# A change to a kernel

A Trainium2 kernel in raw Bass. Each change is traced through the code before it is run; then its result is given, and at the end why.

## The inputs

The reference program's inputs, by name, type and shape:

~~~text
x: float32 [12500, 16]
src: int32 [400000]
dst: int32 [400000]
edge_attr_8: float32 [400000, 8]
node_vec1: float32 [12500, 1]
L0_gnn_W1: float32 [16, 96]
L0_gnn_a_src1: float32 [3, 32]
L0_gnn_a_dst1: float32 [3, 32]
L0_gnn_b1: float32 [96]
L0_gnn_W2: float32 [96, 32]
L0_gnn_a_src2: float32 [1, 32]
L0_gnn_a_dst2: float32 [1, 32]
L0_gnn_b2: float32 [32]
L0_gnn_Wf: float32 [32, 16]
L0_gnn_bf: float32 [16]
L1_gnn_W1: float32 [16, 32]
L1_gnn_b1: float32 [32]
L1_gnn_gamma: float32 [32]
L1_gnn_beta: float32 [32]
L1_gnn_W2: float32 [32, 16]
L1_gnn_b2: float32 [16]
L2_gnn_W1: float32 [64, 32]
L2_gnn_b1: float32 [64]
L2_gnn_W2: float32 [16, 64]
L2_gnn_b2: float32 [16]
L3_gnn_W_msg_tp: float32 [16, 8, 16]
L3_gnn_W_msg_lin: float32 [16, 16]
L3_gnn_W_upd_tp: float32 [16, 16, 16]
L3_gnn_W_upd_lin: float32 [16, 16]
~~~

## The kernel

This version passes the check below. Parts that the changes do not touch are left out, as marked.

~~~python
import numpy as np
import concourse.bass as bass
from concourse import mybir
from contextlib import ExitStack
F32 = mybir.dt.float32
BF16 = mybir.dt.bfloat16
F16 = mybir.dt.float16
I32 = mybir.dt.int32
ALU = mybir.AluOpType
ACT = mybir.ActivationFunctionType
AX = mybir.AxisListType
P = 128
N, E = 12500, 400000
LANE = E // P
CH = 125
NCH = LANE // CH
PAIRS = NCH // 2
GRP = 5
NG = CH // GRP
DG = 4
DC = DG * GRP
SG = NG - DG
SC = SG * GRP
LS = NCH * SC
NT = 100
NP = NT * P
XT = 25
FULL, REST = N // P, N % P
D = 16
BE = 4
PC = 40
# ... lines 32 to 37 stand in the diff
C2 = 32
HID = 64
DE = 8
BIG = 1e30
SELU_ALPHA, SELU_SCALE = 1.6732632423543772, 1.0507009873554805
class Chain:
    def __init__(self, eng, sem):
        self.eng, self.sem, self.n, self.base, self.starts = eng, sem, 0, [], []
# ... lines 46 to 60 left out
def over_chunks(eng, body, chain=None, per=0):
    with eng.Fori(0, PAIRS) as j:
        if chain:
            chain.enter(j, 2 * per)
        body(2 * j, 0, j)
        body(2 * j + 1, 1, j)
        if chain:
            chain.leave(PAIRS, 2 * per)
    body(NCH - 1, 0, PAIRS)
# ... lines 70 to 75 left out
class Ctx:
    def __init__(self, nc, stack):
        self.nc, self.stack, self.count = nc, stack, 0
    def sb(self, name, shape, dt=F32):
        return self.stack.enter_context(self.nc.sbuf_tensor(name, shape, dt))[tuple(slice(None) for _ in shape)]
    def ps(self, name, shape, dt=F32):
        return self.stack.enter_context(self.nc.psum_tensor(name, shape, dt))[tuple(slice(None) for _ in shape)]
    def sem(self, name):
        sem = self.stack.enter_context(self.nc.semaphore(name))
        self.stack.callback(self.nc.sync.sem_clear, sem)
        return sem
    def pool_dma_sem(self, name):
        sem = self.stack.enter_context(self.nc.semaphore(name))
# ... lines 89 to 95 left out
def node_linear(k, name, src, w, out, K, M):
    groups = NT // GRP
    with ExitStack() as st:
        c = Ctx(k.nc, st)
        stage = [c.sb(f"{name}_stage{b}", [P, GRP, K]) for b in range(2)]
# ... lines 101 to 103 left out
        staged, transposed, copied, product, evacuated = (
            c.sem(name + s) for s in ("_staged", "_transposed", "_copied", "_product", "_evacuated"))
        with k.nc.Block() as block:
# ... lines 107 to 134 left out
            def _(pe):
                def transpose(n, b):
                    pe.wait_ge(staged, n + 1)
                    pe.nop(nofuse=True)
                    for g in range(GRP):
                        mm = pe.transpose(pT[b][:, g * P:(g + 1) * P], stage[b][:, g, :], k.ident[:, :])
                    mm.then_inc(transposed, 1)
                def multiply(n, b, first=False):
                    pe.wait_ge(copied, n + 1)
                    if not first:
                        pe.wait_ge(evacuated, n - 1)
                    for g in range(GRP):
                        mm = pe.matmul(pO[b][:, g * M:(g + 1) * M], tT[b][:, g * P:(g + 1) * P], w,
                                       start=True, stop=True)
                    mm.then_inc(product, 1)
# ... lines 150 to 210 left out
        stored = c.sem(name + "_stored")
# ... lines 212 to 236 left out
            c.sem(name + s) for s in ("_out", "_in", "_step", "_shifted", "_back"))
        got, sent = c.pool_dma_sem(name + "_got"), c.pool_dma_sem(name + "_sent")
        buf, table = k.lanes[0:P, 0:F], k.carried[0:P + 1, 0:F]
# ... lines 240 to 276 left out
    tab = k.dram(name + "_tab", [NP, 3])
# ... lines 278 to 280 left out
        row = c.sb(name + "_row", [P, 3])
# ... lines 282 to 289 left out
        got, step = c.pool_dma_sem(name + "_got"), c.sem(name + "_step")
# ... lines 291 to 308 left out
def extract(k, name, scans, order, out, F, op):
    with ExitStack() as st:
# ... lines 311 to 313 left out
        staged, joined = ([c.sem(f"{name}_{s}{b}") for b in range(2)] for s in ("staged", "joined"))
        got = [c.pool_dma_sem(f"{name}_got{b}") for b in range(2)]
# ... lines 316 to 346 left out
def spread(k, name, values, F, table, first):
    view = table_view(k, F, E + NP)
    with ExitStack() as st:
# ... lines 350 to 352 left out
        staged = c.sem(name + "_staged")
        sent, got = c.pool_dma_sem(name + "_sent"), c.pool_dma_sem(name + "_got")
        with k.nc.Block() as block:
            @block.gpsimd
            def _(g):
# ... lines 358 to 368 left out
                g.indirect_dma_start(out=first, out_offset=None, in_=table,
                                     in_offset=bass.IndirectOffsetOnAxis(ap=k.first_dst[:, 0:1], axis=0)
                                     ).then_inc(got, 16)
                g.wait_ge(got, 16)
def table_view(k, F, n):
    return k.spread_buf[0:n * F].rearrange("(r f) -> r f", f=F)
def gather_column_loop(g, k, i, j, b, table, G, stage, staged, freed, credit, got, index, count=CH, begun=None):
    g.wait_ge(freed[b], (j + 1) * credit)
    g.tensor_copy(stage[b][:, 0:count], index[:, bass.ds(i * CH, count)]).then_inc(staged[b], 1)
    g.wait_ge(staged[b], j + 1)
    g.nop(nofuse=True)
    for t in range(count):
        if begun and t % GRP == 0:
            g.sem_inc(begun, 1)
        g.indirect_dma_start(out=G[b][:, t, :], out_offset=None, in_=table,
                             in_offset=bass.IndirectOffsetOnAxis(ap=stage[b][:, t:t + 1], axis=0)
                             ).then_inc(got[b], 16)
def setup(k, x, src, dst):
    c = k
    with ExitStack() as st:
# ... lines 389 to 395 left out
        with k.nc.Block() as block:
            @block.sync
            def _(s):
                s.dma_start(c.dst_i[:, :], dst.rearrange("(p c) -> p c", p=P)).then_inc(loaded, 16)
                s.dma_start(c.src_i[:, :], src.rearrange("(p c) -> p c", p=P)).then_inc(loaded, 16)
# ... lines 401 to 413 left out
            def _(g):
                g.iota(iota_i[:, :], pattern=[[1, P]], base=0, channel_multiplier=0).then_inc(step, 1)
                g.iota(part_i[:, :], pattern=[[0, 1]], base=0, channel_multiplier=1).then_inc(step, 1)
            @block.vector
            def _(v):
# ... lines 419 to 425 left out
                ch(v.tensor_scalar(c.ident[:, :], c.iota[:, :], c.part[:, 0:1], None, ALU.is_equal))
                ch(v.tensor_scalar(c.before[:, :], c.iota[:, :], c.part[:, 0:1], None, ALU.is_gt))
                ch(v.memset(c.ones[:, :], 1.0))
                ch(v.tensor_copy(c.ident_b[:, :], c.ident[:, :]))
                ch(v.tensor_scalar(c.ident128_b[:, :], c.ident[:, :], float(P), None, ALU.mult))
                ch(v.memset(c.earlier[:, 0:(GRP - 1) * P], 1.0))
                ch(v.tensor_scalar(c.earlier[:, (GRP - 1) * P:], c.iota[:, :], c.part[:, 0:1], None, ALU.is_lt))
                ch(v.memset(c.node_mask[:, :], 1.0))
                ch(v.memset(c.node_mask[:, FULL + 1:NT], 0.0))
                ch(v.tensor_scalar(c.node_mask[:, FULL:FULL + 1], c.part[:, 0:1], float(REST), None, ALU.is_lt))
                v.wait_ge(loaded, 96)
                ch(v.tensor_tensor(c.keep_d[:, 0:1], c.dst_i[:, 0:1], lane_first[:, :], ALU.is_equal))
                ch(v.tensor_tensor(c.keep_d[:, 1:LANE], c.dst_i[:, 1:LANE], c.dst_i[:, 0:LANE - 1], ALU.is_equal))
# ... lines 439 to 445 stand in the diff
    with ExitStack() as st:
        t = Ctx(k.nc, st).sb(name + "_t", [P, LANE], I32)
        def body(v, ch):
            ch(v.tensor_scalar(t[:, :], src_i[:, :], P - 1, None, ALU.bitwise_and))
            ch(v.tensor_copy(lo[:, :], t[:, :]))
            ch(v.tensor_scalar(t[:, :], src_i[:, :], 7, None, ALU.logical_shift_right))
            ch(v.tensor_copy(hi[:, :], t[:, :]))
        vector_block(k, name, body)
def order_tables(k, name, counts, order, lane_edges):
    with ExitStack() as st:
        c = Ctx(k.nc, st)
        pt = c.ps(name + "_pt", [P, 512])
# ... lines 458 to 470 left out
        with k.nc.Block() as block:
# ... lines 472 to 476 left out
            def _(g):
                g.iota(idx[:, :], pattern=[[P, NT]], base=E, channel_multiplier=1).then_inc(iotad, 1)
# ... lines 479 to 513 left out
def new_order(k, name):
    o = {}
    for f in ("start", "some", "none_neg", "cross", "count"):
        o[f] = k.sb(f"{name}_{f}", [P, NT])
    for f in ("end", "end_lane", "begin"):
        o[f] = k.sb(f"{name}_{f}", [P, NT], I32)
    for f in ("mend_from", "mend_to"):
        o[f] = k.sb(f"{name}_{f}", [P, 1], I32)
    o["whole_row"] = k.dram(f"{name}_whole_row", [1, P])
    return o
def scan_chunk(v, ch, data, keep, carry, F, op=ALU.mult, op1=ALU.add, at=0):
    for f in range(F):
        ch.loose(v.tensor_tensor_scan(data[:, :, at + f], keep, data[:, :, at + f], carry[:, f:f + 1], op, op1))
# ... lines 527 to 533 stand in the diff
    digits_of = ((k.dst_lo, k.dst_hi), (k.src_lo, k.src_hi))
    counts = (k.by_dst["count"], k.by_src["count"], k.src_direct)
    steps, most = histogram_steps()
    made = [sum(4 * -(-n // GRP) for _, n, _ in steps[0:q + 1]) for q in range(len(steps))]
    oh_lo = [[c.sb(f"{name}_oh_lo{o}{b}", [P, most, P], BF16) for b in range(2)] for o in range(2)]
    oh_hi = [[c.sb(f"{name}_oh_hi{o}{b}", [P, most, NT], BF16) for b in range(2)] for o in range(2)]
# ... lines 540 to 546 stand in the diff
        for r in range(SPREAD_PIECES):
            a.dma_start(flat[r], zeros[:, :]).then_inc(zeroed, 16)
        a.wait_ge(zeroed, 16 * SPREAD_PIECES)
    def vector_first(v):
        v.memset(zeros[:, :], 0.0).then_inc(zero_made, 1)
        v.memset(oh_lo[0][0][:, 0:2, :], 0.0).then_inc(cleared, 1)
        v.wait_ge(cleared, 1)
    def vector(v, ch, i, q, b, landed):
        start, n, _ = steps[q]
        v.wait_ge(used, i * len(steps) + q + 1)
        for first in range(0, n, GRP):
            m = min(GRP, n - first)
            part = slice(first, first + m)
            at = bass.ds(i * CH + start + first, m)
            landed(start + first + 1)
            for o, (lo, hi) in enumerate(digits_of):
                v.tensor_tensor(oh_lo[o][b][:, part, :], bc(lo[:, at], [P, m, P], 2),
                                bc(k.iota[:, :], [P, m, P], 1), ALU.is_equal).then_inc(ready, 1)
                v.tensor_tensor(oh_hi[o][b][:, part, :], bc(hi[:, at], [P, m, NT], 2),
                                bc(k.iota[:, 0:NT], [P, m, NT], 1), ALU.is_equal).then_inc(ready, 1)
    def vector_last(v):
        v.wait_ge(used, NCH * len(steps) + 2)
        for o in range(3):
            v.tensor_copy(counts[o][:, :], acc[o][:, 0:NT]).then_inc(counted, 1)
    def tensor_first(pe):
        pe.wait_ge(cleared, 1)
        for o in range(3):
            mm = pe.matmul(acc[o][:, 0:NT], oh_lo[0][0][:, 0, :], oh_lo[0][0][:, 1, 0:NT], start=True, stop=True,
                           skip_group_check=True)
        mm.then_inc(used, 2)
    def tensor(pe, i, q, b):
        start, n, direct = steps[q]
        pe.wait_ge(ready, i * made[-1] + made[q])
        for o in range(2):
            for g in range(n):
                mm = pe.matmul(acc[2 if o and direct else o][:, 0:NT], oh_lo[o][b][:, g, :], oh_hi[o][b][:, g, :],
                               start=False, stop=True, skip_group_check=True)
        mm.then_inc(used, 1)
    return LongSteps(vector, tensor, len(steps), 0, vector_first=vector_first, vector_last=vector_last,
                     tensor_first=tensor_first, scalar=scalar)
class LongSteps:
    def __init__(self, vector, tensor, steps, chained, vector_first=None, vector_last=None, tensor_first=None,
                 scalar=None):
        none = lambda eng: None
        self.vector, self.tensor, self.steps, self.chained = vector, tensor, steps, chained
        self.vector_first, self.vector_last = vector_first or none, vector_last or none
        self.tensor_first, self.scalar = tensor_first or none, scalar or none
    def vector_chunk(self, v, ch, i, b, landed):
        for q in range(self.steps):
            self.vector(v, ch, i, q, (b * self.steps + q) % 2, landed)
    def tensor_chunk(self, pe, i, b):
        for q in range(self.steps):
            self.tensor(pe, i, q, (b * self.steps + q) % 2)
class Side:
    def __init__(self, vector, tensor, steps, ranges, vector_first=None, vector_last=None, tensor_first=None,
                 scalar=None, tensor_rows=None):
        none = lambda eng: None
        self.vector, self.tensor, self.steps, self.ranges = vector, tensor, steps, ranges
# ... lines 605 to 611 stand in the diff
        G = [c.sb(f"{name}_G{b}", [P, CH, F]) for b in range(2)]
        S = [c.sb(f"{name}_S{b}", [P, CH, heads]) for b in range(2)]
        stage = [c.sb(f"{name}_stage{b}", [P, CH], I32) for b in range(2)]
        neg = c.sb(name + "_neg", [P, CH])
        side = side(k, c, name + "h")
        staged = [c.sem(f"{name}_staged{b}") for b in range(2)]
        got = [c.pool_dma_sem(f"{name}_got{b}") for b in range(2)]
# ... lines 619 to 639 stand in the diff
                    ch.wait()
                    v.tensor_copy(carry[:, 0:heads], S[b][:, CH - 1, :]).then_inc(scanned, 1)
                    v.wait_ge(scanned, i + 1)
                over_chunks(v, chunk, ch, 1 + heads + side.chained)
# ... lines 644 to 651 stand in the diff
            @block.sync
# ... lines 653 to 664 stand in the diff
    FX = F - heads
    FO = heads * FX + heads
    with ExitStack() as st:
        c = Ctx(k.nc, st)
        G = [c.sb(f"{name}_G{b}", [P, CH, F]) for b in range(2)]
        X = [c.sb(f"{name}_X{b}", [P, CH, 2 * heads]) for b in range(2)]
        W = [c.sb(f"{name}_W{b}", [P, CH, FO]) for b in range(2)]
        begin = c.sb(name + "_begin", [P, CH])
        e1 = c.sb(name + "_e1", [P, CH, heads])
        loaded = [c.sem(f"{name}_loaded{b}") for b in range(2)]
        stored = [c.sem(f"{name}_stored{b}") for b in range(2)]
        scanned, step, logits, probs = (c.sem(name + s) for s in ("_scanned", "_step", "_logits", "_probs"))
        with k.nc.Block() as block:
            @block.sync
            def _(s):
                for b in range(2):
                    s.sem_inc(stored[b], 16)
                def load(i, b):
                    s.dma_start(G[b][:, :, :],
                                edges.rearrange("p (c f) -> p c f", f=F)[:, cols(i), :]).then_inc(loaded[b], 16)
                    s.dma_start(X[b][:, :, :],
                                rows(table_view(k, 2 * heads, E))[:, cols(i), :]).then_inc(loaded[b], 16)
                def chunk(i, b, j, more):
                    s.wait_ge(scanned, i + 1)
                    s.dma_start(rows(scans)[:, cols(i), :], W[b][:, :, :]).then_inc(stored[b], 16)
                    if more:
                        load(i + 2, b)
# ... lines 692 to 699 left out
                s.wait_ge(stored[0], 16 * (PAIRS + 2))
                s.wait_ge(stored[1], 16 * (PAIRS + 1))
            @block.vector
            def _(v):
                ch = Chain(v, step)
                ch(v.memset(carry[:, 0:FO], 0.0))
                def chunk(i, b, j):
# ... lines 707 to 716 left out
                    v.tensor_tensor(W[b][:, :, heads * FX:FO], e1[:, :, :], X[b][:, :, heads:2 * heads],
                                    ALU.subtract).then_inc(logits, 1)
# ... lines 719 to 727 left out
                    v.tensor_copy(carry[:, 0:FO], W[b][:, CH - 1, :]).then_inc(scanned, 1)
# ... lines 729 to 732 left out
                def chunk(i, b, j):
                    a.wait_ge(logits, i + 1)
                    a.activation(W[b][:, :, heads * FX:FO], W[b][:, :, heads * FX:FO], ACT.Exp).then_inc(probs, 1)
                over_chunks(a, chunk)
def gcn_gather(k, name, table, values, left, scans, carry, side):
    with ExitStack() as st:
        c = Ctx(k.nc, st)
        G = [c.sb(f"{name}_G{b}", [P, CH, D]) for b in range(2)]
        stage = [c.sb(f"{name}_stage{b}", [P, PCH], I32) for b in range(2)]
        staged = [c.sem(f"{name}_staged{b}") for b in range(2)]
        got = [c.pool_dma_sem(f"{name}_got{b}") for b in range(2)]
        stored = [c.sem(f"{name}_stored{b}") for b in range(2)]
        scanned, step = c.sem(name + "_scanned"), c.sem(name + "_step")
        side = side(k, c, name + "h")
        match = Match(k, c, name + "m", left)
# ... lines 748 to 784 left out
                def chunk(i, b, j):
                    for m in range(max(NB + 1, side.groups)):
                        if m < side.groups:
                            side.tensor_rows(pe, i, side.ranges[0][0] + m)
                        if m < NB:
                            match.multiply(pe, i, m)
                        if 1 <= m <= NB:
                            match.collapse(pe, i, m - 1)
                        if m < side.groups:
                            side.tensor(pe, i, side.ranges[0][0] + m, False)
# ... lines 795 to 802 left out
                def chunk(i, b, more=True):
                    if more:
                        for m in range(NB):
                            match.reload(s, i, m)
                    s.wait_ge(scanned, i + 1)
                    s.dma_start(rows(scans)[:, cols(i), :], G[b][:, :, :]).then_inc(stored[b], 16)
# ... lines 809 to 818 left out
    steps = -(-SG // per)
# ... lines 820 to 840 left out
    def tensor(pe, i, q, b):
        pe.wait_ge(used, i * steps + q + 1)
        for e in range(len(groups(q)) * GRP):
            at = bass.ds(i * CH + DC + q * per * GRP + e, 1)
            pe.matmul(pB[b][:, e * P:(e + 1) * P], k.src_lo[:, at].to_broadcast([P, P]), k.ident_b[:, :],
                      start=True, stop=False)
            mm = pe.matmul(pB[b][:, e * P:(e + 1) * P], k.src_hi[:, at].to_broadcast([P, P]), k.ident128_b[:, :],
                           start=False, stop=True)
        mm.then_inc(rowed, 1)
    return LongSteps(vector, tensor, steps, steps + SG * (GRP + 1), tensor_first=lambda pe: pe.sem_inc(used, 2))
def count_before_group(k, c, name, q0, groups, table_in):
# ... lines 852 to 854 left out
    table = k.free_place
# ... lines 856 to 860 left out
    rowed, hot, hotT, looked, added, copied, ranked = (
        c.sem(name + s) for s in ("_rowed", "_hot", "_hotT", "_looked", "_added", "_copied", "_ranked"))
    def vector(v, ch, i, q):
        n = i * groups + (q - q0)
        at = bass.ds(i * CH + q * GRP, GRP)
# ... lines 866 to 879 left out
    def tensor_first(pe):
        pe.matmul(pT[:, 0:NT], k.ident[:, :], table_in[:, :], start=True, stop=True,
                  skip_group_check=True).then_inc(added, 1)
# ... lines 883 to 888 left out
    def tensor(pe, i, q, direct):
        n = i * groups + (q - q0)
        pe.wait_ge(hotT, n + 1)
        pe.wait_ge(copied, n + 1)
        for g in range(GRP):
            mm = pe.matmul(pR[:, g * NT:(g + 1) * NT], loT[:, g, :], table[:, :], start=True, stop=True)
        mm.then_inc(looked, 1)
        for g in range(GRP):
            mm = pe.matmul(pT[:, 0:NT], oh_lo[:, g, :], oh_hi[:, g, :], start=False, stop=True,
                           skip_group_check=True)
        mm.then_inc(added, 1)
# ... lines 900 to 905 left out
def scatter_column_loop(g, k, i, j, b, view, M, stage, staged, ready, sent, parts=1):
# ... lines 907 to 915 left out
def match_rows(k, name):
    with ExitStack() as st:
# ... lines 918 to 921 left out
        part = c.sb(name + "_part", [PC, NCH * P], I32)
        both = c.sb(name + "_both", [PC, 2, NCH * P], F16)
        staged, transposed, step, stored = (c.sem(name + s) for s in ("_staged", "_transposed", "_step", "_stored"))
        with k.nc.Block() as block:
            @block.tensor
            def _(pe):
                pe.wait_ge(staged, 1)
                for i in range(NCH):
                    mm = pe.transpose(turned[:, i * P:(i + 1) * P], src_f[:, i, :], k.ident[:, :])
# ... lines 931 to 950 left out
class Match:
    def __init__(self, k, c, name, left):
        self.k = k
        self.part = [c.sb(f"{name}_part{n}", [P, MJ * MR, D], PART_T) for n in range(PARTS)]
        self.left = left
        self.row = c.sb(name + "_row", [P, 2, PC * P], F16)
        self.hot = [c.sb(f"{name}_hot{b}", [P, MJ, BE * P], PART_T) for b in range(2)]
        self.kept = [c.sb(f"{name}_kept{b}", [P, BE * P]) for b in range(2)]
        self.first = c.sb(name + "_first", [P, MJ])
        self.slot = c.sb(name + "_slot", [P, 1])
        self.slots = c.sb(name + "_slots", [P, MR])
        self.fold = c.sb(name + "_fold", [P, D])
        self.acc = [c.ps(f"{name}_acc{b}", [P, 512]) for b in range(2)]
        self.out = c.ps(name + "_out", [P, 512])
        self.rows_in = [c.sem(f"{name}_rows_in{m}") for m in range(NB)]
        self.split, self.heated, self.multiplied, self.masked, self.folded, self.emptied = (
            c.sem(name + s) for s in ("_split", "_heated", "_multiplied", "_masked", "_folded", "_emptied"))
    def vector_first(self, v, ch, values):
        k = self.k
        ch(v.tensor_scalar(self.first[:, :], k.iota[:, 0:MJ], float(P), k.part[:, 0:1], ALU.mult, ALU.add))
        grid = k.ident[:, :].rearrange("p (r f) -> p r f", f=D)
# ... lines 972 to 975 left out
        for part in self.part:
            ch(v.tensor_scalar(part[:, NT:, :].rearrange("p r f -> p (r f)"), k.iota[:, 0:(MJ * MR - NT) * D], 0.0, None, ALU.mult))
        ch(v.tensor_copy(self.left[:, :, :], values))
        for part in self.part[0:PARTS - 1]:
            ch(v.tensor_copy(part[:, 0:NT, :], self.left[:, :, :]))
            ch(v.tensor_tensor(self.left[:, :, :], self.left[:, :, :], part[:, 0:NT, :], ALU.subtract))
        v.tensor_copy(self.part[PARTS - 1][:, 0:NT, :], self.left[:, :, :]).then_inc(self.split, 1)
        v.sem_inc(self.masked, 2)
        v.sem_inc(self.emptied, 2)
    def tensor_first(self, pe):
        pe.sem_inc(self.multiplied, 2)
        pe.sem_inc(self.folded, 2)
        pe.wait_ge(self.split, 1)
    def load(self, s, i, m):
        at = slice(m * BE * P, (m + 1) * BE * P)
        for h in range(2):
            s.dma_start(self.row[:, h, at],
                        self.k.match[h][bass.ds(i, 1), at].to_broadcast([P, BE * P])).then_inc(self.rows_in[m], 16)
    def reload(self, s, i, m):
        s.wait_ge(self.masked, i * NB + m + 3)
        self.load(s, i + 1, m)
    def heat(self, v, i, m):
        v.wait_ge(self.rows_in[m], i * 32 + 32)
        v.wait_ge(self.multiplied, i * NB + m + 1)
        for j in range(MJ):
            v.tensor_scalar(self.hot[m % 2][:, j, :], self.row[:, 0, m * BE * P:(m + 1) * BE * P],
                            self.first[:, j:j + 1], None, ALU.is_equal).then_inc(self.heated, 1)
    def multiply(self, pe, i, m):
        n = i * NB + m
        pe.wait_ge(self.heated, n * MJ + MJ)
        pe.wait_ge(self.masked, n + 1)
        for j in range(MJ):
            for part in range(PARTS):
                mm = pe.matmul(self.acc[m % 2][:, :],
# ... lines 1010 to 1012 left out
        mm.then_inc(self.multiplied, 1)
    def mask(self, v, i, m):
        n = i * NB + m
        v.wait_ge(self.multiplied, n + 3)
        v.wait_ge(self.folded, n + 1)
        v.scalar_tensor_tensor(out=self.kept[m % 2][:, :], in0=self.row[:, 1, m * BE * P:(m + 1) * BE * P],
                               scalar=self.slot[:, 0:1], in1=self.acc[m % 2][:, :],
                               op0=ALU.is_equal, op1=ALU.mult).then_inc(self.masked, 1)
    def collapse(self, pe, i, m):
        n = i * NB + m
        pe.wait_ge(self.masked, n + 3)
        pe.wait_ge(self.emptied, n + 1)
        at = (m % 2) * 256
        for e in range(BE):
            mm = pe.matmul(self.out[:, at + e * D:at + (e + 1) * D], self.kept[m % 2][:, e * P:(e + 1) * P],
                           self.fold[:, :], start=True, stop=True)
        mm.then_inc(self.folded, 1)
    def empty(self, v, G, i, m):
        n = i * NB + m
        v.wait_ge(self.folded, n + 3)
# ... lines 1033 to 1038 stand in the diff
        self.wide = wide
        self.oh_lo = [c.sb(f"{name}_ohl{b}", [P, P]) for b in range(2)]
        self.oh_hi = [c.sb(f"{name}_ohh{b}", [P, NT]) for b in range(2)]
        self.acc = c.ps(name + "_acc", [P, self.BANKS, 512])
        self.made, self.added, self.hot, self.out_sem = (
            c.sem(name + s) for s in ("_made", "_added", "_hot", "_outs"))
        self.w = NT // self.BANKS
    def vector_first(self, v):
        for b in range(2):
            v.memset(self.wide[b][:, :, :], 0.0).then_inc(self.hot, 1)
            v.memset(self.oh_lo[b][:, :], 0.0).then_inc(self.hot, 1)
        v.wait_ge(self.hot, 4)
    def tensor_first(self, pe):
        pe.wait_ge(self.hot, 4)
        for b in range(2):
            self.products(pe, b, b == 0)
    def products(self, pe, b, start):
        for q in range(self.BANKS):
            mm = pe.matmul(self.acc[:, q, 0:self.w * D], self.oh_lo[b][:, :],
                           self.wide[b][:, q * self.w:(q + 1) * self.w, :].rearrange("p t d -> p (t d)"),
                           start=start, stop=True, skip_group_check=True)
        mm.then_inc(self.added, 1)
    def vector(self, v, k, M, i, d, b):
        m = i * DC + d
        at = bass.ds(i * CH + d, 1)
        v.wait_ge(self.added, m + 1)
        v.tensor_tensor(self.oh_lo[b][:, :], k.iota[:, :], k.src_lo[:, at].to_broadcast([P, P]),
                        ALU.is_equal).then_inc(self.made, 1)
        v.tensor_tensor(self.oh_hi[b][:, :], k.iota[:, 0:NT], k.src_hi[:, at].to_broadcast([P, NT]),
                        ALU.is_equal).then_inc(self.hot, 1)
        v.wait_ge(self.hot, m + 5)
        v.tensor_tensor(self.wide[b][:, :, :], bc(self.oh_hi[b][:, :], [P, NT, D], 2),
                        M[:, bass.ds(d, 1), 0:D].to_broadcast([P, NT, D]), ALU.mult).then_inc(self.made, 1)
    def tensor(self, pe, i, d, b):
        pe.wait_ge(self.made, (i * DC + d) * 2 + 2)
        self.products(pe, b, False)
    def vector_last(self, v, out):
        v.wait_ge(self.added, NCH * DC + 2)
        for q in range(self.BANKS):
            v.tensor_copy(out[:, q * self.w:(q + 1) * self.w, :],
                          self.acc[:, q, 0:self.w * D].rearrange("p (t d) -> p t d", d=D)).then_inc(self.out_sem, 1)
# ... lines 1080 to 1082 left out
def sheaf_edges(k, name, table, scans, messages, first, carry, w1, b1, w2, b2, direct, wide):
    F = D + 1
    with ExitStack() as st:
        c = Ctx(k.nc, st)
        G = [c.sb(f"{name}_G{b}", [P, CH, F]) for b in range(2)]
        X = [c.sb(f"{name}_X{b}", [P, CH, F]) for b in range(2)]
        M = [c.sb(f"{name}_M{b}", [P, CH, F]) for b in range(2)]
        O = c.sb(name + "_O", [P, CH, D])
        stage = [c.sb(f"{name}_stage{b}", [P, CH], I32) for b in range(2)]
# ... lines 1092 to 1101 left out
        both = c.ps(name + "_pTV", [P, 1024])
# ... lines 1103 to 1105 left out
        staged = [c.sem(f"{name}_staged{b}") for b in range(2)]
        rstaged = [c.sem(f"{name}_rstaged{b}") for b in range(2)]
        got = [c.pool_dma_sem(f"{name}_got{b}") for b in range(2)]
# ... lines 1109 to 1112 left out
        stored = c.sem(name + "_stored")
# ... lines 1114 to 1116 left out
        HALF = GRP * P // 2
        with k.nc.Block() as block:
# ... lines 1119 to 1137 left out
            def _(v):
# ... lines 1139 to 1152 left out
                def chunk(i, b, j, direct_before):
# ... lines 1154 to 1159 left out
                    def pair_group(q):
                        at = bass.ds(q * GRP, GRP)
# ... lines 1162 to 1168 left out
                    def group_dots(q):
                        at = bass.ds(q * GRP, GRP)
# ... lines 1171 to 1298 left out
                def chunk(i, b, j):
                    copy(i * NG)
                    with a.Fori(0, NG - 1) as q:
                        relu(i * NG + q)
                        copy(i * NG + q + 1)
                    relu(i * NG + (NG - 1))
# ... lines 1305 to 1308 left out
                def load(i, b):
                    s.dma_start(X[b][:, :, :], rows(table_view(k, F, E))[:, cols(i), :]).then_inc(loaded[b], 16)
                def chunk(i, b, j, more):
                    s.wait_ge(scanned, i + 1)
                    s.dma_start(rows(scans)[:, cols(i), :], O[:, :, :]).then_inc(stored, 16)
                    if more:
                        load(i + 2, b)
# ... lines 1316 to 1327 left out
        G = [c.sb(f"{name}_G{b}", [P, SC, F]) for b in range(2)]
# ... lines 1329 to 1331 left out
        stored = [c.sem(f"{name}_stored{b}") for b in range(2)]
# ... lines 1333 to 1344 left out
                def load(i, b):
                    s.dma_start(G[b][:, :, :], rows(messages, LS)[:, cols(i, SC), :]).then_inc(loaded[b], 16)
                def chunk(i, b, j, more):
                    s.wait_ge(scanned, i + 1)
                    s.dma_start(rows(scans, LS)[:, cols(i, SC), :], O[b][:, :, :]).then_inc(stored[b], 16)
                    if more:
                        load(i + 2, b)
# ... lines 1352 to 1390 left out
def product_edges(k, name, attr, messages, first, w, direct, wide):
    with ExitStack() as st:
        c = Ctx(k.nc, st)
        X = [c.sb(f"{name}_X{b}", [P, CH, D]) for b in range(2)]
        A = [c.sb(f"{name}_A{b}", [P, CH, DE]) for b in range(2)]
        M = [c.sb(f"{name}_M{b}", [P, CH, D]) for b in range(2)]
# ... lines 1397 to 1411 left out
        with k.nc.Block() as block:
# ... lines 1413 to 1459 left out
            def _(pe):
                pe.sem_inc(transposed, 1)
                def transpose(n):
                    pe.wait_ge(outered, n + 1)
                    for g in range(GRP):
                        mm = pe.transpose(pT[:, g * P:(g + 1) * P],
                                          outer[:, g, :, :].rearrange("p i j -> p (i j)"), k.ident[:, :])
                    mm.then_inc(transposed, 1)
                def multiply(n):
                    pe.wait_ge(copied, n + 1)
                    for g in range(GRP):
                        mm = pe.matmul(pM[:, g * D:(g + 1) * D], outT[:, g * P:(g + 1) * P], w[:, :],
                                       start=True, stop=True)
                    mm.then_inc(product, 1)
                def chunk(i, b, j):
                    with pe.Fori(0, DG + 1) as q:
                        transpose(i * NG + q)
                        multiply(i * NG + q)
                    with pe.Fori(0, DC // 2) as m:
                        for half in range(2):
                            n = i * NG + 2 * m + (DG + 1 + half)
                            transpose(n)
                            sums.tensor(pe, i, 2 * m + half, half)
                            multiply(n)
# ... lines 1484 to 1501 left out
            def _(s):
                def load(i, b):
                    s.dma_start(X[b][:, :, :], rows(table_view(k, D, E))[:, cols(i), :]).then_inc(loaded[b], 16)
                    s.dma_start(A[b][:, :, :], rows(attr)[:, cols(i), :]).then_inc(loaded[b], 16)
# ... lines 1506 to 1514 left out
def program(nc, x, src, dst, attr, w, out):
    with ExitStack() as st:
        k = Ctx(nc, st)
        k.src_i = k.sb("src_i", [P, LANE], I32)
        k.keep_d = k.sb("keep_d", [P, LANE])
        k.ident = k.sb("ident", [P, P])
        k.iota = k.sb("iota", [P, P])
        k.part = k.sb("part", [P, 1])
        k.before = k.sb("before", [P, P])
# ... lines 1524 to 1526 left out
        k.earlier = k.sb("earlier", [P, GRP * P])
# ... lines 1528 to 1533 left out
        carry = k.sb("carry", [P, 51])
        first = k.sb("first", [P, SPREAD_F])
# ... lines 1536 to 1540 left out
        k.match = [k.dram(f"match{h}", [NCH, PC * P], F16) for h in range(2)]
# ... lines 1542 to 1557 left out
                k.h2 = Ctx(nc, s2).sb("h2", [P, NT, C2 + 2])
# ... lines 1559 to 1564 left out
        stored = k.sem("out_stored")
# ... lines 1566 to 1572 left out
def load_small(k, name, copies):
    with ExitStack() as st:
        loaded = Ctx(k.nc, st).sem(name + "_loaded")
        with k.nc.Block() as block:
            @block.sync
            def _(s):
                with k.nc.allow_non_contiguous_dma("small weights"):
                    for dst, src in copies:
                        s.dma_start(dst, src).then_inc(loaded, 16)
                s.wait_ge(loaded, 16 * len(copies))
def row_bc(ap, n=P):
    return ap.rearrange("(a f) -> a f", a=1).to_broadcast([n, ap.shape[0]])
def gat1(k, w, dst, carry, first, y):
    nc = k.nc
    F = D + H1
    edges = k.dram("edges1", [P, LANE * F])
    maxes, scans = k.dram("maxes1", [E + P, H1]), k.dram("scans1", [E + P, H1 * D + H1])
    tab, stab = k.dram("tab1", [NP, F]), k.dram("stab1", [NP, 2 * H1])
    h2 = k.h2
    with ExitStack() as st:
        c = Ctx(nc, st)
        w1 = c.sb("g1_w1", [D, H1 * C1])
        a1 = c.sb("g1_a1", [D, 2, H1 * C1])
        wa = c.sb("g1_wa", [D, 2, H1])
        w1d = c.sb("g1_w1d", [H1 * D, H1 * C1])
        b1 = c.sb("g1_b1", [P, H1 * C1])
        w2 = c.sb("g1_w2", [H1 * C1, C2 + 2])
        a2 = c.sb("g1_a2", [H1 * C1, 2, C2])
        t2 = c.sb("g1_t2", [H1 * C1, 2, C2])
# ... lines 1602 to 1607 stand in the diff
            (a1[:, 0, :], row_bc(w["L0_gnn_a_src1"].rearrange("h c -> (h c)"), D)),
            (a1[:, 1, :], row_bc(w["L0_gnn_a_dst1"].rearrange("h c -> (h c)"), D)),
            (b1[:, :], row_bc(w["L0_gnn_b1"])),
            (w2[:, 0:C2], w["L0_gnn_W2"]),
            (a2[:, 0, :], row_bc(w["L0_gnn_a_src2"].rearrange("h c -> (h c)"), H1 * C1)),
            (a2[:, 1, :], row_bc(w["L0_gnn_a_dst2"].rearrange("h c -> (h c)"), H1 * C1)),
        ] + [(w1d[D * h:D * h + D, C1 * h:C1 * h + C1], w["L0_gnn_W1"][:, C1 * h:C1 * h + C1]) for h in range(H1)])
        def fold(v, ch):
            for s in range(2):
                ch(v.tensor_tensor(a1[:, s, :], a1[:, s, :], w1[:, :], ALU.mult))
                ch(v.tensor_reduce(wa[:, s, :], a1[:, s, :].rearrange("p (h c) -> p h c", h=H1), axis=AX.X,
                                   op=ALU.add))
# ... lines 1620 to 1625 stand in the diff
            c1 = Ctx(nc, s1)
            k.dst_lo, k.dst_hi = (c1.sb(n, [P, LANE], BF16) for n in ("dst_lo", "dst_hi"))
            with ExitStack() as s0:
# ... lines 1629 to 1635 stand in the diff
        gat_between(k, "g1", H1, al, sv, pself, maxes, stab, carry, first)
        gat_weigh(k, "g1w", F, H1, edges, scans, first, carry)
        FO = H1 * D + H1
        lane_carries(k, "g1c", carry[:, 0:FO], FO, k.by_dst, ALU.add, scans)
        with ExitStack() as s3:
            c3 = Ctx(nc, s3)
            agg = c3.sb("g1_agg", [P, NT, FO])
            h1 = c3.sb("g1_h1", [P, NT, H1 * C1])
            extract(k, "g1x", scans, k.by_dst, agg, FO, ALU.add)
            with ExitStack() as s4:
                gat_normalise(k, "g1n", agg, k.x, pself, H1, D, Ctx(nc, s4))
            node_linear(k, "g1b", agg[:, :, 0:H1 * D], w1d[:, :], h1, H1 * D, H1 * C1)
# ... lines 1648 to 1651 left out
def gat_between(k, name, heads, al, sv, pself, maxes, stab, carry, first):
    lane_carries(k, name + "m", carry[:, 0:heads], heads, k.by_dst, ALU.max, maxes)
    extract(k, name + "e", maxes, k.by_dst, pself, heads, ALU.max)
    with ExitStack() as st:
        c = Ctx(k.nc, st)
        step, logits, probs = c.sem(name + "b_step"), c.sem(name + "b_logits"), c.sem(name + "b_probs")
        with k.nc.Block() as block:
            @block.vector
            def _(v):
# ... lines 1661 to 1669 left out
                v.tensor_tensor(pself[:, :, :], pself[:, :, :], m, ALU.subtract).then_inc(logits, 1)
# ... lines 1671 to 1690 left out
def gat2(k, w, carry, first, y):
    nc = k.nc
    F = C2 + 1
    edges = k.dram("edges2", [P, LANE * F])
    maxes, scans = k.dram("maxes2", [E + P, 1]), k.dram("scans2", [E + P, F])
    tab, stab = k.dram("tab2", [NP, F]), k.dram("stab2", [NP, 2])
# ... lines 1697 to 1788 left out
        part = c.sb(name + "_part", [P, HG])
# ... lines 1790 to 1829 left out
    tab = k.dram("tab5", [NP, D + 1])
# ... lines 1831 to 1852 left out
            ch(v.tensor_tensor(xd[:, :, D], k.by_dst["count"][:, :], k.by_src["count"][:, :], ALU.add))
# ... lines 1854 to 1882 left out
    tab = k.dram("tab6", [NP, D])
# ... lines 1884 to 1957 left out
~~~

## The check

Each version is built for the chip and then run in the instruction-level simulator with its race detector on. The run must end, and the outputs must be finite and agree with the reference within bounds. A version can fail by a data race, a semaphore race, a deadlock, NaN or inf, wrong values, a read of memory that it has not written, or a refusal by the build. The simulator fills memory that was never written with NaN and refuses most reads of bytes that still belong to an earlier tile.

## Change 1, to the kernel above

~~~diff
--- before.py
+++ after.py
@@ -32,6 +32,8 @@
 PARTS, PART_T = 2, mybir.dt.float32r
 NB = PC // BE
 PCH = CH - PC
+LE, LB, LR = 3, 8, 4
+LC = CH - LE * LB
 MR = P // D
 MJ = -(-NT // MR)
 H1, C1 = 3, 32
@@ -439,7 +441,7 @@
                 v.tensor_reduce(c.whole[:, :], c.keep_d[:, :], axis=AX.X, op=ALU.min).then_inc(made, 1)
                 v.wait_ge(made, 1)
 SPREAD_F = 17
-SPREAD_PIECE = 4250
+SPREAD_PIECE = NT * (C2 + 2)
 SPREAD_PIECES = (E + NP) * SPREAD_F // (P * SPREAD_PIECE) + 1
 SPREAD_SIZE = SPREAD_PIECES * P * SPREAD_PIECE
 def digits(k, name, src_i, lo, hi):
@@ -527,7 +529,7 @@
     ch.wait()
     ch(v.tensor_copy(carry[:, 0:F], data[:, CH - 1, at:at + F]))
 def histogram_steps():
-    size = 4 * GRP
+    size = 2 * GRP
     steps = [(at, min(size, DC - at), True) for at in range(0, DC, size)] + [(at, min(size, CH - at), False) for at in range(DC, CH, size)]
     return steps, max(n for _, n, _ in steps)
 def histograms(k, c, name):
@@ -540,7 +542,7 @@
     acc = [c.ps(f"{name}_acc{o}", [P, 512]) for o in range(3)]
     cleared, ready, used, counted, zero_made, zeroed = (
         c.sem(name + s) for s in ("_cleared", "_ready", "_used", "_counted", "_zero_made", "_zeroed"))
-    zeros = c.sb(name + "_zeros", [P, SPREAD_PIECE])
+    zeros = k.h2[:, :, :].rearrange("p t f -> p (t f)")
     def scalar(a):
         a.wait_ge(zero_made, 1)
         flat = k.spread_buf[:].rearrange("(r p f) -> r p f", p=P, f=SPREAD_PIECE)
@@ -605,7 +607,7 @@
         self.groups = sum(end - start for start, end, _ in ranges)
         self.vector_first, self.vector_last = vector_first or none, vector_last or none
         self.tensor_first, self.scalar, self.tensor_rows = tensor_first or none, scalar or none, tensor_rows
-def gat_gather(k, name, table, F, heads, edges, maxes, carry, side):
+def gat_gather(k, name, table, F, heads, edges, maxes, carry, side, lookup=None):
     FX = F - heads
     with ExitStack() as st:
         c = Ctx(k.nc, st)
@@ -619,21 +621,40 @@
         stored = [c.sem(f"{name}_stored{b}") for b in range(2)]
         scanned, step = c.sem(name + "_scanned"), c.sem(name + "_step")
         begun = c.sem(name + "_begun")
+        match = lookup(k, c, name + "m") if lookup else None
+        count = LC if match else CH
+        begins = -(-count // GRP)
         with k.nc.Block() as block:
             @block.gpsimd
             def _(g):
                 over_chunks(g, lambda i, b, j: gather_column_loop(
-                    g, k, i, j, b, table, G, stage, staged, stored, 32, got, k.src_i, begun=begun))
+                    g, k, i, j, b, table, G, stage, staged, stored, 32, got, k.src_i, count, begun=begun))
             @block.vector
             def _(v):
                 ch = Chain(v, step)
                 ch(v.memset(carry[:, 0:heads], -BIG))
+                if match:
+                    match.vector_first(v, ch)
                 side.vector_first(v)
                 def chunk(i, b, j):
-                    side.vector_chunk(v, ch, i, b, lambda n: v.wait_ge(begun, i * NG + n // GRP + 1))
-                    v.wait_ge(stored[b], (j + 1) * 32)
+                    started = lambda n: v.wait_ge(begun, i * begins + n * count // CH // GRP + 1)
+                    if match:
+                        v.wait_ge(stored[b], (j + 1) * 32)
+                        for m in range(max(LB + 2, side.steps)):
+                            if m < LB:
+                                match.heat(v, i, m)
+                            if m < side.steps:
+                                side.vector(v, ch, i, m, (b * side.steps + m) % 2, started)
+                            if 1 <= m <= LB:
+                                match.mask(v, i, m - 1)
+                            if 2 <= m <= LB + 1:
+                                match.empty(v, G[b], i, m - 2)
+                        v.wait_ge(match.emptied, (i + 1) * LB + 2)
+                    else:
+                        side.vector_chunk(v, ch, i, b, started)
+                        v.wait_ge(stored[b], (j + 1) * 32)
                     ch(v.tensor_scalar(neg[:, :], k.keep_d[:, cols(i)], 1.0, BIG, ALU.subtract, ALU.mult))
-                    v.wait_ge(got[b], (j + 1) * (16 * CH))
+                    v.wait_ge(got[b], (j + 1) * (16 * count))
                     for h in range(heads):
                         ch.loose(v.tensor_tensor_scan(S[b][:, :, h], neg[:, :], G[b][:, :, FX + h],
                                                       carry[:, h:h + 1], ALU.add, ALU.max))
@@ -644,8 +665,21 @@
                 side.vector_last(v)
             @block.tensor
             def _(pe):
+                if match:
+                    match.tensor_first(pe)
                 side.tensor_first(pe)
-                over_chunks(pe, lambda i, b, j: side.tensor_chunk(pe, i, b))
+                def chunk(i, b, j):
+                    if not match:
+                        side.tensor_chunk(pe, i, b)
+                        return
+                    for m in range(max(LB + 1, side.steps)):
+                        if m < LB:
+                            match.multiply(pe, i, m)
+                        if 1 <= m <= LB:
+                            match.collapse(pe, i, m - 1)
+                        if m < side.steps:
+                            side.tensor(pe, i, m, (b * side.steps + m) % 2)
+                over_chunks(pe, chunk)
             @block.scalar
             def _(a):
                 side.scalar(a)
@@ -653,12 +687,21 @@
             def _(s):
                 for b in range(2):
                     s.sem_inc(stored[b], 32)
-                def chunk(i, b, j):
+                def chunk(i, b, j, more=True):
+                    if match:
+                        for m in range(LB if more else LB - LR):
+                            match.reload(s, i, m)
                     s.wait_ge(scanned, i + 1)
                     s.dma_start(edges.rearrange("p (c f) -> p c f", f=F)[:, cols(i), :],
                                 G[b][:, :, :]).then_inc(stored[b], 16)
                     s.dma_start(rows(maxes)[:, cols(i), :], S[b][:, :, :]).then_inc(stored[b], 16)
-                over_chunks(s, chunk)
+                if match:
+                    for m in range(LR):
+                        match.load(s, 0, m)
+                with s.Fori(0, PAIRS) as j:
+                    chunk(2 * j, 0, j)
+                    chunk(2 * j + 1, 1, j)
+                chunk(NCH - 1, 0, PAIRS, False)
                 s.wait_ge(stored[0], 32 * (PAIRS + 2))
                 s.wait_ge(stored[1], 32 * (PAIRS + 1))
 def gat_weigh(k, name, F, heads, edges, scans, first, carry):
@@ -1033,6 +1076,93 @@
         at = (m % 2) * 256
         v.tensor_copy(G[:, PCH + m * BE:PCH + (m + 1) * BE, :],
                       self.out[:, at:at + BE * D].rearrange("p (e f) -> p e f", f=D)).then_inc(self.emptied, 1)
+class HeadLookup:
+    def __init__(self, k, c, name, left, fold):
+        self.k, self.left, self.fold, self.W = k, left, fold, D + H1
+        self.part = [c.sb(f"{name}_part{n}", [P, MJ * MR, D], PART_T) for n in range(PARTS)]
+        self.row = c.sb(name + "_row", [P, 2, LR, LE * P], F16)
+        self.hot = c.sb(name + "_hot", [P, MJ, LE * P], PART_T)
+        self.kept = c.sb(name + "_kept", [P, LE * P])
+        self.first = c.sb(name + "_first", [P, MJ])
+        self.slot = c.sb(name + "_slot", [P, 1])
+        self.slots = c.sb(name + "_slots", [P, MR])
+        self.acc = [c.ps(f"{name}_acc{b}", [P, 512]) for b in range(2)]
+        self.out = c.ps(name + "_out", [P, 512])
+        self.rows_in = [c.sem(f"{name}_rows_in{m}") for m in range(LR)]
+        self.split, self.heated, self.multiplied, self.masked, self.folded, self.emptied = (
+            c.sem(name + s) for s in ("_split", "_heated", "_multiplied", "_masked", "_folded", "_emptied"))
+    def vector_first(self, v, ch):
+        k = self.k
+        ch(v.tensor_scalar(self.first[:, :], k.iota[:, 0:MJ], float(P), k.part[:, 0:1], ALU.mult, ALU.add))
+        grid = k.ident[:, :].rearrange("p (r f) -> p r f", f=D)
+        ch(v.tensor_reduce(self.fold[:, 0:D], grid.rearrange("p r f -> p f r"), axis=AX.X, op=ALU.add))
+        ch(v.tensor_reduce(self.slots[:, :], grid, axis=AX.X, op=ALU.add))
+        ch(v.tensor_tensor(self.slots[:, :], self.slots[:, :], k.iota[:, 0:MR], ALU.mult))
+        ch(v.tensor_reduce(self.slot[:, :], self.slots[:, :], axis=AX.X, op=ALU.add))
+        for part in self.part:
+            ch(v.tensor_scalar(part[:, NT:, :].rearrange("p r f -> p (r f)"), k.iota[:, 0:(MJ * MR - NT) * D], 0.0,
+                               None, ALU.mult))
+        ch(v.tensor_copy(self.part[0][:, 0:NT, :], k.x[:, :, :]))
+        ch(v.tensor_tensor(self.left[:, :, :], k.x[:, :, :], self.part[0][:, 0:NT, :], ALU.subtract))
+        v.tensor_copy(self.part[1][:, 0:NT, :], self.left[:, :, :]).then_inc(self.split, 1)
+        v.sem_inc(self.masked, 2)
+        v.sem_inc(self.emptied, 2)
+    def tensor_first(self, pe):
+        pe.sem_inc(self.multiplied, 2)
+        pe.sem_inc(self.folded, 2)
+        pe.wait_ge(self.split, 1)
+    def load(self, s, i, m):
+        first = (PC - LE * LB + m * LE) * P
+        for h in range(2):
+            s.dma_start(self.row[:, h, m % LR, :],
+                        self.k.match[h][bass.ds(i, 1), first:first + LE * P].to_broadcast([P, LE * P])
+                        ).then_inc(self.rows_in[m % LR], 16)
+    def reload(self, s, i, m):
+        s.wait_ge(self.masked, i * LB + m + 3)
+        if m + LR < LB:
+            self.load(s, i, m + LR)
+        else:
+            self.load(s, i + 1, m + LR - LB)
+    def heat(self, v, i, m):
+        v.wait_ge(self.rows_in[m % LR], i * (32 * LB // LR) + 32 * (m // LR + 1))
+        v.wait_ge(self.multiplied, i * LB + m + 2)
+        for j in range(MJ):
+            v.tensor_scalar(self.hot[:, j, :], self.row[:, 0, m % LR, :], self.first[:, j:j + 1], None,
+                            ALU.is_equal).then_inc(self.heated, 1)
+    def multiply(self, pe, i, m):
+        n = i * LB + m
+        pe.wait_ge(self.heated, n * MJ + MJ)
+        pe.wait_ge(self.masked, n + 1)
+        for j in range(MJ):
+            for part in range(PARTS):
+                mm = pe.matmul(self.acc[m % 2][:, 0:LE * P],
+                               self.part[part][:, j * MR:(j + 1) * MR, :].rearrange("p r f -> p (r f)"),
+                               self.hot[:, j, :], start=j == 0 and part == 0,
+                               stop=j == MJ - 1 and part == PARTS - 1)
+        mm.then_inc(self.multiplied, 1)
+    def mask(self, v, i, m):
+        n = i * LB + m
+        v.wait_ge(self.multiplied, n + 3)
+        v.wait_ge(self.folded, n + 2)
+        v.scalar_tensor_tensor(out=self.kept[:, :], in0=self.row[:, 1, m % LR, :], scalar=self.slot[:, 0:1],
+                               in1=self.acc[m % 2][:, 0:LE * P], op0=ALU.is_equal,
+                               op1=ALU.mult).then_inc(self.masked, 1)
+    def collapse(self, pe, i, m):
+        n = i * LB + m
+        pe.wait_ge(self.masked, n + 3)
+        pe.wait_ge(self.emptied, n + 1)
+        at = (m % 2) * 256
+        for e in range(LE):
+            mm = pe.matmul(self.out[:, at + e * self.W:at + (e + 1) * self.W], self.kept[:, e * P:(e + 1) * P],
+                           self.fold[:, :], start=True, stop=True)
+        mm.then_inc(self.folded, 1)
+    def empty(self, v, G, i, m):
+        n = i * LB + m
+        v.wait_ge(self.folded, n + 3)
+        at = (m % 2) * 256
+        v.tensor_copy(G[:, LC + m * LE:LC + (m + 1) * LE, :],
+                      self.out[:, at:at + LE * self.W].rearrange("p (e f) -> p e f", f=self.W)
+                      ).then_inc(self.emptied, 1)
 class DirectSums:
     BANKS = 4
     def __init__(self, c, name, wide):
@@ -1602,6 +1732,7 @@
         al = c.sb("g1_al", [P, NT, 2 * H1])
         sv = c.sb("g1_sv", [P, NT, 2 * H1])
         pself = c.sb("g1_pself", [P, NT, H1])
+        head_fold = c.sb("g1_head_fold", [P, D + H1])
         vector_block(k, "g1z", lambda v, ch: ch(v.memset(w1d[:, :], 0.0)))
         load_small(k, "g1l", [
             (w1[:, :], w["L0_gnn_W1"]),
@@ -1620,6 +1751,7 @@
                 ch(v.tensor_tensor(t2[:, s, :], a2[:, s, :], w2[:, 0:C2], ALU.mult))
                 ch(v.tensor_reduce(w2[:, C2 + s:C2 + s + 1], t2[:, s, :], axis=AX.X, op=ALU.add))
         vector_block(k, "g1f", fold)
+        load_small(k, "g1h", [(head_fold[r * D:(r + 1) * D, D:D + H1], wa[:, 0, :]) for r in range(MR)])
         node_linear(k, "g1a", k.x, wa[:, :, :].rearrange("p s h -> p (s h)"), al, D, 2 * H1)
         store_nodes(k, "g1t", [k.x[:, :, :], al[:, :, 0:H1]], tab)
         with ExitStack() as s1:
@@ -1629,7 +1761,8 @@
                 dst_i = Ctx(nc, s0).sb("dst_again", [P, LANE], I32)
                 load_small(k, "dl", [(dst_i[:, :], dst.rearrange("(p c) -> p c", p=P))])
                 digits(k, "dd", dst_i, k.dst_lo, k.dst_hi)
-            gat_gather(k, "g1g", tab, F, H1, edges, maxes, carry, histograms)
+            gat_gather(k, "g1g", tab, F, H1, edges, maxes, carry, histograms,
+                       lambda k, c, n: HeadLookup(k, c, n, y, head_fold))
         for name, order, lane_edges in (("g1o", k.by_dst, LANE), ("g1q", k.by_src, LS)):
             order_tables(k, name, order["count"], order, lane_edges)
         mend_tables(k, "g1m", k.by_dst, k.first_dst)
~~~

### Trace

1. The diff, hunk by hunk.
 - Constants: LE=3, LB=8, LR=4, LC=125-24=101.
 - `SPREAD_PIECE` goes from 4250 to 100*34=3400.
 - Histogram step size goes from 20 to 10.
 - `zeros` becomes a view of `k.h2`.
 - `gat_gather` gains `lookup`, `count`, `begins`. Its vector, tensor and sync loops are interleaved with `match`, and the `begun` and `got` thresholds change.
 - `HeadLookup` is new: SBUF part, row, hot, kept, first, slot, slots; three PSUM banks; ten semaphores.
 - `gat1` adds `head_fold`, the DMA "g1h", and the lambda that passes `y` as `left`.

2. Spread pieces. (400000+12800)*17 = 7017600; 128*3400 = 435200; the quotient 16 plus 1 gives 17. `flat[r]` is [128, 3400], and `k.h2[:, :, :].rearrange("p t f -> p (t f)")` is the same. `v.memset(zeros...).then_inc(zero_made, 1)` precedes the scalar DMAs, and `a.wait_ge(zeroed, 16 * SPREAD_PIECES)` waits for 272 before the block ends. The printed write of h2 in `gat1` would come after `gat_gather`. Nothing reads h2 as activations in between, so the loan closes.

3. Histogram steps. range(0,20,10) gives 2 and range(20,125,10) gives 11, the last of 5 columns: 13 steps, `most`=10. `made` rises by 8 twelve times and then by 4, ending at 100, which matches 4*25 increments per chunk. Buffer parity (b*13+q)%2 equals (13i+q)%2. The vector engine waits for `used` at i*13+q+1; with the initial 2, that means step s-2 has been consumed. At the end 25*13+2 agrees. `tensor_first` still finds two rows in `oh_lo[0][0]`.

4. Pacing by `begun`. A chunk increments it for t=0,5,...,100, which is 21 times, and `begins`=ceil(101/5)=21. The largest n is 121: 121*101//125=97, 97//5=19, plus 1 is 20. With no lookup the expression reduces to n//5+1, at most 25. Neither exceeds its chunk's supply. `got` expects 16*101 per visit, and `count` is passed in the position before `begun`.

5. Do the eight lookups cover the columns not gathered? `first = (PC - LE * LB + m * LE) * P`: m=0 starts at local column 16, and PCH+16=85+16=101=LC. m=7 ends at (16+21)*128+384=5120=PC*P. `empty` writes G columns 101+3m up to 125. Each column is produced once.

6. Row slots. Preload fills m=0..3, so each `rows_in` is 32. `heat` asks for i*64+32*(m//4+1): chunk 0 m=4 asks slot 0 for 64; chunk 1 m=0 asks for 96; chunk 24 m=7 asks slot 3 for 24*64+64=1600. `reload` waits `masked` >= n+3, which is mask n finished, since masked starts at 2. Both reads of slot m%4 are then past. The previous load was itself awaited by `heat`, so two loads never mix on one semaphore. The last chunk calls only m=0..3, loading 4..7, so no row 25 is read.

7. Single buffers. `heat` n waits multiplied n+2, which after the initial 2 is multiply n-1 done: `hot` is free. `mask` n waits folded n+2, collapse n-1 done: `kept` is free. `multiply` n waits masked n+1, mask n-2 done: `acc[m % 2]` is free, and LB=8 keeps parity across chunks. `collapse` n waits emptied n+1, empty n-2 done, for its half of `out`.

8. Can the queues block one another? Vector trip m is heat m, histogram m, mask m-1, empty m-2; PE trip m is multiply m, collapse m-1, histogram m. At m=0, heat 0 needs multiplied 2, given by `sem_inc`; histogram 0 needs used 1 of the initial 2. At m=5, heat 5 needs multiply 4, whose PE predecessors need mask 3 at most, done in vector trip 4. Mask 4 needs multiply 4 and collapse 3, both available. At m=9, empty 7 needs collapse 7 (PE trip 8), which needs mask 7 (vector trip 8). Trips 10 to 12 carry histograms only. Sync waits for masks and then `scanned`; store i-2 was issued earlier, so `stored[b]` arrives. No cycle appears.

9. PSUM. Three histogram banks plus three make six of eight. The matmul width is 384; each half of `out` uses 57 columns from 0 or 256. Collapse m-1 starts once mask m-1 finishes, just as the vector engine turns to empty m-2 in the other half of that bank. Is that a conflict? The Trainium skill's PSUM page says a TensorE write against a VectorE read of one bank and quadrant collides even at different addresses, so the overlap is a hardware concern. Bytes are disjoint. The unchanged `Match.collapse` and `empty` carry exactly these waits (emptied n+1, folded n+3) on one bank split at 256, though the vector order there is left out. The risk stays partly open: it matters only if the check watches whole banks.

10. Values. `part` holds x in two float32r pieces; rows with hi≥100 are zeroed. `hot` matches j*128+p, `mask` keeps slot r, and `collapse` contracts with `head_fold`: columns 0:16 are the repeated identity, 16:19 are `wa[:, 0, :]` in each 16-row block. The table is `[k.x, al[:, :, 0:H1]]`, al being x times wa, so column order and width 19 agree; differences are rounding.

11. Writers before readers. `wa` is final at the end of block "g1f". The eight DMAs fill partitions 0..127 of columns 16:19 and are awaited with 16*8. `vector_first` fills 0:16 with chained steps, and `split` gates PE. G's matched columns are written after the `stored[b]` wait and read after `emptied` reaches (i+1)*8+2. Where `k.match` is filled relative to `gat1`, and the shape of `y`, lie in left-out lines.

12. Legality and space. No GpSimd operand is in PSUM; `mask` takes one PSUM input. New bytes per partition: hot 19968, part 13312, row 6144, kept 1536, under 300 of small tiles: about 41 KB. Given back: zeros 17000, oh_lo 10240, oh_hi 8000, about 35 KB. Net growth is about 6 KB; the total cannot be formed.

13. Weighing. The counts, slots and covering close on the printed lines. The riskiest new access is `empty` reading one half of `out` while `collapse` writes the other; `pe.wait_ge(self.emptied, n + 1)` orders the same half. What remains is the shared bank, the unseen call of `match_rows` and the unseen space total. The forecast is a pass.

Verdict before the run: it passes the check (chance of passing: 75 in 100).

### Result

The version failed with a data race.

~~~text
PsumBankConflict: PSUM bank conflict (core 0): PE WRITE(g1gm_out) and the earlier DVE READ(g1gm_out) both use PSUM bank 5, partitions 0-31, and nothing orders them: the earlier instruction is DVE instruction #160 and engine PE is only synchronized with DVE instructions through #159.
Prior Instruction I-1823 : DVE TensorCopy wait:S[g1gm_folded]>=R[DVE_tmp_1701] out=[dt.float32@g1g_G0_set+1919:[[2375, 128], [1, 57]]] in=[dt.float32@g1gm_out_set:[[512, 128], [1, 57]]]  update:S[g1gm_emptied]++1
Current Instruction I-3563 :  PE Matmult wait:S[g1gm_emptied]>=R[PE_tmp_3468] out=[dt.float32@g1gm_out_set+256:[[512, 128], [1, 19]]] in=[dt.float32@g1_head_fold_set:[[19, 128], [1, 19]], dt.float32@g1gm_kept_set:[[384, 128], [1, 128]]] start_tensor_calc=True stop_tensor_calc=True tile_size=(128, 128) tile_position=(0, 0) 
~~~

## Trying a fix

Step 9 found this. `empty` 0, DVE #160, reads bank 5 at offset 0, while `collapse` 1 writes at +256; its waits reach only mask 1, #159. `collapse` n must wait for `empty` n-1, so for n+2, counting the initial 2.

~~~diff
--- before.py
+++ after.py
@@ -1151,5 +1151,5 @@
         n = i * LB + m
         pe.wait_ge(self.masked, n + 3)
-        pe.wait_ge(self.emptied, n + 1)
+        pe.wait_ge(self.emptied, n + 2)
         at = (m % 2) * 256
         for e in range(LE):
~~~

The new wait puts `empty` n-1 before `collapse` n, and `folded` already puts `collapse` n before `empty` n, so PE and DVE alternate on the bank. No cycle arises: `empty` n-1 follows mask n on DVE and needs only `collapse` n-1. The first collapse passes on the initial 2. What remains is a hidden fault in left-out lines, the shape of `y`, the filling of `k.match` or the values. A pass is likely. Chance of passing: 86 in 100.

The patched version passed the check.

The run confirms that the wait leaves no race or deadlock in the simulator and that the values agree; the patched version was not run on a chip. The patch cures the fault with one changed threshold. It gives up the overlap of `collapse` n with `empty` n-1, which one bank does not allow. Six of eight banks are in use, so a separate bank for each half of `out` could keep that overlap; this was not tried.

## Why change 1 failed

The deciding rule is in both the message and the Trainium skill's PSUM page: accesses by two engines must be ordered per bank and quadrant, disjoint columns included. The page reports error 1004 and wrong reads when such accesses overlap, so a run of the failing version on the chip could go wrong too (not run). Before the change `gat_gather` had no lookup and no `out` bank, so these lines had nothing to protect.

The trace in hindsight. Step 9 reached the exact pair: "Collapse m-1 starts once mask m-1 finishes, just as the vector engine turns to empty m-2 in the other half of that bank." It stated the page's rule and then set it aside with "Bytes are disjoint" and "it matters only if the check watches whole banks". The first is true but does not help; the second is false, because the collision is a fault of the chip whatever the check watches. It leaned on `Match`, which has the same waits, although it noted that the vector order there is not printed. That order is likely what protects `Match`.

The check names data races, and the result reports the bank conflict as one. Working `pe.wait_ge(self.emptied, n + 1)` at n=1 gives 2, which the initial increment already meets, and the vector trip prints mask before empty.

Step 13 then answered this access with the same-half wait, which does not order the shared bank, and forecast a pass although it listed the shared bank as remaining. Step 2 speaks of "the printed write of h2 in `gat1`", but the printed lines only bind `h2 = k.h2`; the write itself is in left-out lines, so its order rests on them. The other recounted figures hold: 13 steps, 21 begins, slot thresholds up to 1600, about 41 KB added and 35 KB returned. The patched version passed with all of them unchanged.

To carry over. When two halves of one PSUM bank are used as a double buffer between TensorE and VectorE, check that every write to either half is ordered, before or after, against every read of the other half in the same quadrant as well; work out which vector instruction each PE wait reaches and whether the read is issued before or after it.
